# A change to a kernel

A Trainium2 kernel in raw Bass. Each change is traced through the code before it is run; then its result is given, and at the end why.

## The inputs

From the reference program:

~~~python
kernel_name = 'mk_xattn_ffn_d1_seqx_r8_50bb1d'
~~~

The reference program's inputs, by name, type and shape:

~~~text
x: float32 [64, 64, 256]
ctx_2048: float32 [64, 64, 256]
L0_xattn_q_w: float32 [256, 256]
L0_xattn_q_b: float32 [256]
L0_xattn_k_w: float32 [256, 256]
L0_xattn_k_b: float32 [256]
L0_xattn_v_w: float32 [256, 256]
L0_xattn_v_b: float32 [256]
L0_xattn_k_img_w: float32 [256, 256]
L0_xattn_k_img_b: float32 [256]
L0_xattn_v_img_w: float32 [256, 256]
L0_xattn_v_img_b: float32 [256]
L0_xattn_o_w: float32 [256, 256]
L0_xattn_o_b: float32 [256]
L0_xattn_norm_q_w: float32 [256]
L0_xattn_norm_k_w: float32 [256]
L0_xattn_norm_k_img_w: float32 [256]
L0_ffn_gate_w: float32 [8, 256]
L0_ffn_w1: float32 [8, 352, 256]
L0_ffn_w2: float32 [8, 256, 176]
~~~

## The kernel

This version passes the check below. Parts that the changes do not touch are left out, as marked.

~~~python
from contextlib import ExitStack
import numpy as np
import concourse.bass as bass
from concourse import mybir
ALU = mybir.AluOpType
ACT = mybir.ActivationFunctionType
AX = mybir.AxisListType
F32 = mybir.dt.float32
F32R = mybir.dt.float32r
F16 = mybir.dt.float16
BF16 = mybir.dt.bfloat16
I32 = mybir.dt.int32
U32 = mybir.dt.uint32
P = 128
B, L, D = 64, 64, 256
NH, HD = 16, 16
NE, FI = 8, 176
KC = D // P
NB = P // L
T = B * L
NT = T // P
NPAIR = NH // 2
NQ = NPAIR // KC
KX = D + HD
VW = HD + 1
IMG_LEN = 257
DG = D + NE
assert L <= IMG_LEN
REG = T + P
ROWS = NE * REG + P
ROW = D + 2
NSLOT = 72
RING = 12
YRING = 4
assert NSLOT * P >= 2 * T + NE * (P - 1) - P + 1 and NSLOT % RING == 0 and RING % YRING == 0
EW = 2 * KC * FI + 2 * D
FA, FB = P, FI - P
WS = NE * EW // NT
assert WS * NT == NE * EW
SKEW = 4
LAST = NT + 7
class Tile:
    def __init__(self, j, s):
        self.n = j * SKEW + s
        self.slot = s % SKEW
        self.par = s % 2
        self.quad = j + s // SKEW
        self.pair = j * 2 + s // 2
        self.live = not isinstance(j, int) or 0 <= self.n < NT
        self.twins = j * 2 + s // 2
def need(eng, sem, value):
    if isinstance(value, int) and value <= 0:
        return
    eng.wait_ge(sem, value)
def need_alone(eng, passed, sem, value):
    need(eng, sem, value)
    if not isinstance(value, int):
        eng.sem_inc(passed, 1)
def build(nc, x, ctx_t, w_proj, w_out, w_exp, w_gate, bias, norm_q, norm_k, out):
    sorted_rows = nc.dram_tensor("sorted_rows", (ROWS, ROW), F32, kind="Internal").ap()
    expert_out = nc.dram_tensor("expert_out", (2 * T, D), F32, kind="Internal").ap()
    with ExitStack() as stack:
        build_in(nc, stack, x, ctx_t, w_proj, w_out, w_exp, w_gate, bias, norm_q, norm_k, out,
                 sorted_rows, expert_out)
def build_in(nc, stack, x, ctx_t, w_proj, w_out, w_exp, w_gate, bias, norm_q, norm_k, out,
             sorted_rows, expert_out):
    def sb(name, shape, dt):
        return stack.enter_context(nc.sbuf_tensor(name, shape, dt))
    def sem(name):
        return stack.enter_context(nc.semaphore(name))
    bank = stack.enter_context(nc.psum_tensor("bank", [P, 8, 512], F32))
# ... lines 72 to 74 left out
    ones_b = sb("ones_b", [P, P], BF16)
    head_of = sb("head_of", [P, NPAIR, P], BF16)
    expert_no = sb("expert_no", [P, NE], F32)
    slot_no = sb("slot_no", [1, NSLOT], F32)
# ... lines 79 to 110 left out
    ms_eps = sb("ms_eps", [P, 2, 2], F32)
    r_qk = sb("r_qk", [P, 2, 2], F32)
    v_sb = sb("v_sb", [P, 2, 2, NPAIR, VW], F32)
    v_bd = sb("v_bd", [P, 2, NB, 2, NPAIR * VW], F32)
    qp = sb("qp", [P, 2, NQ, 2, KC, NB, L], F16)
    q_hl = sb("q_hl", [P, 2, D], F16)
    late = sb("late", [P, 4096], F32)
    qn = late[:, 0:D]
    kn = late[:, D:D + 2 * 2 * KX].rearrange("p (b x) -> p b x", b=2)
    kp = late[:, D + 4 * KX:D + 4 * KX + 4 * 2 * P].bitcast(F16).rearrange(
        "p (u n b c q l) -> p u n b c q l", u=2, n=2, b=NB, c=KC, q=2)
    neg_max = sb("neg_max", [P, 2, P], BF16)
    neg_max_t = sb("neg_max_t", [P, 2, P], BF16)
    probs = sb("probs", [P, 2, NB * NPAIR * L], F32)
    wp_f = probs[:, :, :].rearrange("p a b -> p (a b)")
    r_sum = sb("r_sum", [P, 2, NH], F32)
# ... lines 127 to 158 left out
    def words(t, pattern):
        return t.rearrange(pattern)
# ... lines 161 to 179 left out
    def flat(t):
        return t.rearrange("p q l -> p (q l)")
    def k_parts(t, part):
        return kp[:, t.par, part].rearrange("p b c q l -> p (c q) b l")
# ... lines 184 to 195 left out
    dve_setup = sem("dve_setup")
# ... lines 197 to 201 left out
    names = """ln1_stats ln1_mean ln1_veps ln1_rstd ln1_shift xn_ready x_transposed xt_h_ready xt_l_ready
        ct_h_ready ct_ready k_projected projected v_ready q_squared k_squared qk_veps qk_rstd qn_ready kn_ready
        k_transposed k_h_ready k_l_ready q_transposed q_h_ready q_l_ready max_scored max_found neg_hi_ready neg_max_ready
        neg_max_transposed neg_max_t_ready scored probs_ready weighed sum_inverted att_ready
        att_transposed at_h_ready at_l_ready o_projected x1_ready ln2_stats ln2_mean ln2_veps
        ln2_rstd row_ready row2_ready x_gate_ready logit_ready we_h_ready we_ready ids_set""".split()
    S = {n: sem(n) for n in names}
    pair_names = "tops no_ready gap_ready choice_ready e_gap_ready routed place_ready filled_new place_sel place_sum place_set weight_set1 weight_set2 weight_set3".split()
    R = {n: sem(n) for n in pair_names}
# ... lines 211 to 215 left out
    F = {n: sem(n) for n in names2}
# ... lines 217 to 220 left out
    qp_bank = bank[:, 1, :]
    kv_bank = bank[:, 2, :]
    kq_bank = bank[:, 3, :]
    score_bank = bank[:, 4:6, :].rearrange("p a b -> p (a b)")
# ... lines 225 to 228 left out
    SETUP_POOL = 21
    SETUP_POOL_FIRST = 6
    SETUP_DVE = 15
    SETUP_DVE_QK = 13
    SETUP_DVE_ONES = 8
    WQK = 2 * KC * D
    def send_pads(eng, first):
        eng.wait_ge(plan, 1)
        for e in range(first, NE, 2):
            at = eng.value_load(pad_at[0:1, e:e + 1], min_val=0, max_val=NE * REG)
            eng.dma_start(sorted_rows[bass.ds(at, P), :], pad_rows[:, :]).then_inc(pads_sent, 16)
    @block.sync
    def _(sp):
# ... lines 242 to 255 left out
        def load_ctx(t):
            need_alone(sp, sp_passed, S["ct_ready"], t.n - 1)
            sp.dma_start(ctx_in[:, t.par, :], ctx_t[bass.ds(t.n * P, P), :]).then_inc(ctx_loaded[t.par], 16)
        def load_weights(t):
            need_alone(sp, sp_passed, S["we_ready"], t.n - 1)
            sp.dma_start(we_f[:, t.par, :], w_exp[bass.ds(t.n * P, P), :]).then_inc(we_loaded[t.par], 16)
        def spread_q(t):
            need_alone(sp, sp_passed, S["q_l_ready"], t.n + 1)
            need_alone(sp, sp_passed, S["scored"], t.n - 1)
            if t.n == 0:
                sp.wait_ge(q_cleared, 1)
            for g in range(NQ):
                part = slice(g * 2 * HD, (g + 1) * 2 * HD)
                sp.dma_start(qp[part, t.par, g, :, :, :, :].rearrange("p n c b l -> p (n c b l)"),
                             q_hl[part, :, :].rearrange("p n x -> p (n x)")).then_inc(q_spread[t.par], 16)
        def spread_v(t):
            need_alone(sp, sp_passed, S["v_ready"], t.n + 1)
            need_alone(sp, sp_passed, S["weighed"], t.n - 1)
            for b in range(NB):
                for q in range(2):
                    sp.dma_start(v_bd[q * L:(q + 1) * L, t.par, b, q, :],
                                 v_sb[b * L:(b + 1) * L, t.par, q, :, :].rearrange("p g d -> p (g d)")
                                 ).then_inc(v_spread[t.par], 16)
# ... lines 279 to 298 left out
        def row_of(slot):
            return sp.value_load(slot_row[0:1, bass.ds(slot, 1)], min_val=0, max_val=NE * REG)
        def load_slot(r, at):
            sp.dma_start(hs[:, r, :], sorted_rows[bass.ds(at, P), :]).then_inc(hs_loaded[r], 16)
# ... lines 303 to 320 left out
    def _(pool):
        done = [0]
        def setup(ins):
            done[0] += 1
            ins.then_inc(pool_setup, 1)
        def after():
            pool.wait_ge(pool_setup, done[0])
        def ctx_lo(t):
            need_alone(pool, pool_passed, S["ct_h_ready"], t.n + 1)
            need_alone(pool, pool_passed, S["k_projected"], t.n - 1)
            src = ctx_in[:, t.par, :].rearrange("p (c n) -> p c n", c=KC)
            pool.tensor_tensor(ct_l[:, t.par, :, :], src, ct_h[:, t.par, :, :].bitcast(F32),
                               ALU.subtract).then_inc(S["ct_ready"], 1)
        def weights_lo(t):
            need_alone(pool, pool_passed, S["we_h_ready"], t.n + 1)
            cols = bass.ds(t.n * WS, WS)
            pool.tensor_tensor(we_l[:, cols], we_f[:, t.par, :], we_h[:, cols].bitcast(F32),
                               ALU.subtract).then_inc(S["we_ready"], 1)
        def inv_sqrt(t, out_, tmp, in_, scale, eps, ready, mid, done_):
            need_alone(pool, pool_passed, ready, t.n + 1)
            pool.tensor_scalar(tmp, in_, scale, eps, ALU.mult, ALU.add).then_inc(mid, 1)
            need_alone(pool, pool_passed, mid, t.n + 1)
            pool.tensor_tensor(out_, tmp, half_neg[:, 0:tmp.shape[1]], ALU.pow).then_inc(done_, 1)
        def ln1(t):
            need_alone(pool, pool_passed, S["xn_ready"], t.n - 1)
            inv_sqrt(t, rstd[:, t.slot, :], veps[:, t.slot, :], mean_var[:, t.par, 1:2], 1.0, 1e-5,
                     S["ln1_mean"], S["ln1_veps"], S["ln1_rstd"])
            need_alone(pool, pool_passed, S["ln1_rstd"], t.n + 1)
            pool.tensor_scalar(shift[:, t.par, :], mean_var[:, t.par, 0:1], rstd[:, t.slot, :], -1.0, ALU.mult, ALU.mult
                               ).then_inc(S["ln1_shift"], 1)
        def qk_rms(t):
            need_alone(pool, pool_passed, S["qn_ready"], t.n - 1)
            need_alone(pool, pool_passed, S["kn_ready"], t.n - 1)
            need_alone(pool, pool_passed, S["q_squared"], t.n + 1)
            inv_sqrt(t, r_qk[:, t.par, :], ms_eps[:, t.par, :], sumsq[:, t.par, :], 1.0 / D, 1e-6,
                     S["k_squared"], S["qk_veps"], S["qk_rstd"])
        def ln2(t):
            need_alone(pool, pool_passed, S["row_ready"], t.n - 1)
            inv_sqrt(t, rstd2[:, t.slot, :], veps2[:, t.par, :], mean_var2[:, t.par, 1:2], 1.0, 1e-5,
                     S["ln2_mean"], S["ln2_veps"], S["ln2_rstd"])
        def weights(a, b, pp):
            need_alone(pool, pool_passed, R["e_gap_ready"], (a.pair + 1) * 2)
            need_alone(pool, pool_passed, S["row2_ready"], b.n + 1)
            w = row[:, :, a.slot:a.slot + 2, D + 1:D + 2].rearrange("p k m d -> p k (m d)")
            pool.tensor_scalar(one_e[:, :], e_gap[:, pp, :], 1.0, 1.0, ALU.mult, ALU.add).then_inc(R["weight_set1"], 1)
            need_alone(pool, pool_passed, R["weight_set1"], a.pair + 1)
            pool.tensor_tensor(w[:, 0, :], one_e[:, :], one_neg[:, :], ALU.pow).then_inc(R["weight_set2"], 1)
            need_alone(pool, pool_passed, R["weight_set2"], a.pair + 1)
            pool.tensor_tensor(w[:, 1, :], e_gap[:, pp, :], w[:, 0, :], ALU.mult).then_inc(R["weight_set3"], 1)
        def set_ids(t):
            need_alone(pool, pool_passed, S["row2_ready"], t.n + 1)
            pool.tensor_copy(row[:, :, t.slot, D:D + 1].bitcast(I32), result_row[:, :, bass.ds(t.n, 1)]
                             ).then_inc(S["ids_set"], 1)
        def send(t, k):
            need_alone(pool, pool_passed, S["ids_set"], t.n + 1)
            need_alone(pool, pool_passed, R["place_set"], t.pair + 1)
            need_alone(pool, pool_passed, R["weight_set3"], t.pair + 1)
            pool.indirect_dma_start(
                sorted_rows, bass.IndirectOffsetOnAxis(ap=place_i[:, t.slot // 2, k, t.par:t.par + 1], axis=0),
                row[:, k, t.slot, :], None, bounds_check=ROWS - 1, oob_is_err=False
            ).then_inc(row_sent[k][t.slot], 16)
        def turn(j, s):
            if Tile(j, s + 1).live:
                ctx_lo(Tile(j, s + 1))
            if Tile(j, s - 7).live:
                send(Tile(j, s - 7), 1)
            if Tile(j, s).live:
                qk_rms(Tile(j, s))
            if s % 2 == 0 and Tile(j, s - 6).live:
                weights(Tile(j, s - 6), Tile(j, s - 5), (s - 6) // 2 % 2)
            if Tile(j, s - 6).live:
                set_ids(Tile(j, s - 6))
                send(Tile(j, s - 6), 0)
            if Tile(j, s - 3).live:
                ln2(Tile(j, s - 3))
            if Tile(j, s + 2).live:
                ln1(Tile(j, s + 2))
            if Tile(j, s).live:
                weights_lo(Tile(j, s))
        setup(pool.memset(ident[:, :], 0.0))
        setup(pool.memset(half_neg[:, :], -0.5))
        setup(pool.memset(one_neg[:, :], -1.0))
        setup(pool.iota(zero_one[:, 1:2], [[0, 1]], base=0, channel_multiplier=1,
                        allow_small_or_imprecise_dtypes=True))
        pool.wait_ge(pool_setup, 1)
        setup(pool.affine_select(out=ident[:, :], in_=ident[:, :], compare_op=ALU.not_equal, fill=1.0,
                                 base=0, pattern=[[-1, P]], channel_multiplier=1))
        setup(pool.memset(ones_b[:, :], 1.0))
        assert done[0] == SETUP_POOL_FIRST, done[0]
        setup(pool.memset(below[:, :], 0.0))
        setup(pool.memset(head_of[:, :, :], 0.0))
        setup(pool.memset(upto[:, :, :], 1.0))
        after()
        setup(pool.affine_select(out=below[:, :], in_=below[:, :], compare_op=ALU.is_ge, fill=1.0,
                                 base=0, pattern=[[-1, P]], channel_multiplier=1))
        setup(pool.affine_select(out=upto[:, :, :], in_=upto[:, :, :], compare_op=ALU.is_ge, fill=0.0,
                                 base=0, pattern=[[1, NE], [-1, NE]], channel_multiplier=0))
        ln1(Tile(0, 0))
        ln1(Tile(0, 1))
        ctx_lo(Tile(0, 0))
        for base in (0, -NH):
            after()
            v = head_of[0:2 * NH, :, :].rearrange("r g (q m) -> r g q m", q=2)
            setup(pool.affine_select(out=v, in_=v, compare_op=ALU.not_equal, fill=1.0, base=base,
                                     pattern=[[-2, NPAIR], [-1, 2], [0, L]], channel_multiplier=1))
        setup(pool.tensor_copy(ident_b[:, :], ident[:, :]))
        setup(pool.iota(expert_no[:, :], [[1, NE]], base=0, channel_multiplier=0,
                        allow_small_or_imprecise_dtypes=True))
        setup(pool.iota(slot_no[:, :], [[1, NSLOT]], base=0, channel_multiplier=0,
                        allow_small_or_imprecise_dtypes=True))
        setup(pool.iota(filled[:, :], [[REG, NE]], base=0, channel_multiplier=0,
                        allow_small_or_imprecise_dtypes=True))
        setup(pool.iota(region_no[:, :], [[REG, NE]], base=0, channel_multiplier=0,
                        allow_small_or_imprecise_dtypes=True))
        setup(pool.iota(result_row[:, :, :], [[1, 2], [2, NT]], base=0, channel_multiplier=2 * NT))
        setup(pool.memset(pad_rows[:, :], 0.0))
        after()
        setup(pool.iota(pad_rows[:, D:D + 1].bitcast(I32), [[0, 1]], base=2 * T, channel_multiplier=1))
        assert done[0] == SETUP_POOL, done[0]
        pool.memset(qp[:, :, :, :, :, :, :].rearrange("p u g n c b l -> p (u g n c b l)").bitcast(F32), 0.0
                    ).then_inc(q_cleared, 1)
        turns_sp(pool, turn)
        def send_y(j, r):
            need_alone(pool, pool_passed, F["y_ready"], j * RING + r + 1)
            pool.indirect_dma_start(
                expert_out, bass.IndirectOffsetOnAxis(ap=hs[:, r, D:D + 1].bitcast(U32), axis=0),
                y_sb[:, r % YRING, :], None, bounds_check=2 * T - 1, oob_is_err=False
            ).then_inc(y_sent[r % YRING], 16)
        for j in range(NSLOT // RING):
# ... lines 450 to 452 left out
    def _(act):
        def xt_hi(t):
            act.wait_ge(S["x_transposed"], t.n + 1)
            need(act, S["projected"], t.n - 1)
            act.copy(xt_h[:, t.par, :, :], tr_bank[:, 0:D].rearrange("p (c n) -> p c n", c=KC)
                     ).then_inc(S["xt_h_ready"], 1)
        def ln1_norm(t):
            act.wait_ge(S["ln1_shift"], t.n + 1)
            need(act, S["x_transposed"], t.n - 1)
            act.activation(xn[:, t.par, :], x1[:, t.at, :], ACT.Identity, bias=shift[:, t.par, :],
                           scale=rstd[:, t.slot, :]).then_inc(S["xn_ready"], 1)
        def k_hi(t):
            act.wait_ge(S["k_transposed"], t.n + 1)
            need(act, S["scored"], t.n - 1)
            act.copy(k_parts(t, 0), kq_bank.rearrange("p (x b l) -> p x b l", b=NB, l=L)
                     ).then_inc(S["k_h_ready"], 1)
        def q_hi(t):
            act.wait_ge(S["q_transposed"], t.n + 1)
            if t.n >= 1:
                act.wait_ge(q_spread[1 - t.par], (t.n + 1) // 2 * 16 * NQ)
            act.copy(q_hl[:, 0, :], kq_bank[:, 0:D]).then_inc(S["q_h_ready"], 1)
        def ctx_hi(t):
            act.wait_ge(ctx_loaded[t.par], (t.twins + 1) * 16)
            need(act, S["k_projected"], t.n - 1)
            act.copy(ct_h[:, t.par, :, :], ctx_in[:, t.par, :].rearrange("p (c n) -> p c n", c=KC)
                     ).then_inc(S["ct_h_ready"], 1)
        def weights_hi(t):
            act.wait_ge(we_loaded[t.par], (t.twins + 1) * 16)
            act.copy(we_h[:, bass.ds(t.n * WS, WS)], we_f[:, t.par, :]).then_inc(S["we_h_ready"], 1)
        def row_copy(t):
            act.wait_ge(S["row_ready"], t.n + 1)
            if t.quads_ok:
                act.wait_ge(row_sent[1][t.slot], t.quad * 16)
            act.copy(row[:, 1, t.slot, 0:D], row[:, 0, t.slot, 0:D]).then_inc(S["row2_ready"], 1)
        def neg_max_rows(t):
            act.wait_ge(S["neg_max_transposed"], t.n + 1)
            need(act, S["scored"], t.n - 1)
            act.copy(neg_max_t[:, t.par, :], mo_bank[:, 0:P // 2].bitcast(BF16)
                     ).then_inc(S["neg_max_t_ready"], 1)
        def k_square(t):
            act.wait_ge(S["k_projected"], t.n + 1)
            need(act, S["k_squared"], t.n)
            need(act, S["qk_veps"], t.n - 1)
            act.activation(square[:, 1, :], kv_bank[:, 0:D], ACT.Square,
                           accum_out=sumsq[:, t.par, 1:2]).then_inc(S["k_squared"], 1)
        def q_square(t):
            act.wait_ge(S["projected"], t.n + 1)
            need(act, S["q_squared"], t.n)
            act.activation(square[:, 0, :], qp_bank[:, 0:D], ACT.Square,
                           accum_out=sumsq[:, t.par, 0:1]).then_inc(S["q_squared"], 1)
        def v_copy(t):
            act.wait_ge(S["k_projected"], t.n + 1)
            if t.twins_ok:
                act.wait_ge(v_spread[t.par], t.twins * 64)
            else:
                act.wait_ge(dve_setup, SETUP_DVE)
            act.copy(v_sb[:, t.par, :, :, 0:HD],
                     kv_bank[:, D:2 * D].rearrange("p (q g d) -> p q g d", q=2, g=NPAIR)
                     ).then_inc(S["v_ready"], 1)
        def att_hi(t):
            act.wait_ge(S["att_transposed"], t.n + 1)
            need(act, S["o_projected"], t.n - 1)
            act.copy(at_h[:, t.par, :, :], av_bank[:, 0:D].rearrange("p (c n) -> p c n", c=KC)
                     ).then_inc(S["at_h_ready"], 1)
        def softmax_exp(t):
            act.wait_ge(S["scored"], t.n + 1)
            need(act, S["weighed"], t.n - 1)
            act.activation(probs[:, t.par, :], score_bank, ACT.Exp).then_inc(S["probs_ready"], 1)
        def k_scale(t):
            act.wait_ge(S["qk_rstd"], t.n + 1)
            need(act, S["k_transposed"], t.n - 1)
            dst = kn[:, t.par, :].rearrange("p (q x) -> p q x", q=2)[:, :, 0:D].rearrange(
                "p q (g r d) -> p q g r d", g=NPAIR, r=2)[:, :, :, 0, :]
            act.activation(dst, kv_bank[:, 0:D].rearrange("p (g q d) -> p q g d", g=NPAIR, q=2), ACT.Copy,
                           scale=r_qk[:, t.par, 1:2]).then_inc(S["kn_ready"], 1)
        def gap_exp(a, b, pp):
            act.wait_ge(R["gap_ready"], a.pair + 1)
            act.wait_ge(S["ln2_rstd"], b.n + 1)
            for m, t in enumerate((a, b)):
                act.activation(e_gap[:, pp, m:m + 1], gap[:, pp, m:m + 1], ACT.Exp, scale=rstd2[:, t.slot, :]
                               ).then_inc(R["e_gap_ready"], 1)
        def turn(j, s):
            def tile(lag):
                t = Tile(j, s - lag)
                static = isinstance(j, int)
                t.twins_ok = not static or t.n >= 2
                t.quads_ok = not static or t.n >= 4
                t.at = t.n if static else bass.ds(t.n, 1)
                return t
            if tile(1).live:
                k_hi(tile(1))
            if tile(0).live:
                xt_hi(tile(0))
            if tile(-1).live:
                ln1_norm(tile(-1))
            if tile(-1).live:
                ctx_hi(tile(-1))
            if tile(1).live:
                q_hi(tile(1))
            if tile(2).live:
                neg_max_rows(tile(2))
            if tile(0).live:
                k_square(tile(0))
            if tile(0).live:
                q_square(tile(0))
            if tile(3).live:
                att_hi(tile(3))
            if tile(0).live:
                v_copy(tile(0))
            if tile(0).live:
                weights_hi(tile(0))
                k_scale(tile(0))
            if tile(2).live:
                softmax_exp(tile(2))
            if tile(4).live:
                row_copy(tile(4))
            if s % 2 == 1 and tile(5).live:
                gap_exp(tile(5), tile(4), (s - 5) // 2 % 2)
        def split_hi(n):
            act.wait_ge(w_loaded[n], 16)
            act.copy(wp_h[:, 2 * n:2 * n + 2, :, 0:D], wp_f[:, n * WQK:(n + 1) * WQK].rearrange(
                "p (m c n) -> p m c n", m=2, c=KC)).then_inc(w_hi_ready, 1)
        t = Tile(0, 0)
        t.at = 0
        split_hi(0)
        ctx_hi(t)
        act.wait_ge(bias_loaded, 16)
        act.wait_ge(bias_cleared, 1)
        act.copy(bias_hl[0:2, :, 0:D], bias_f).then_inc(bias_parts_ready, 1)
        act.wait_ge(pool_setup, SETUP_POOL_FIRST)
        act.activation(bias_f, bias_f, ACT.Copy, scale=zero_one[:, 1:2]).then_inc(bias_parts_ready, 1)
        ln1_norm(t)
        split_hi(1)
        turns_sp(act, turn)
        send_pads(act, 1)
        def hst_hi(m, p):
            act.wait_ge(F["h2_transposed"], m + 1)
            need(act, F["gate_up"], m - 1)
            act.copy(hst_h[:, p, :, :], bank[:, p, 0:D].rearrange("p (c n) -> p c n", c=KC)
                     ).then_inc(F["h2_h_ready"], 1)
        def silu(m, p):
            act.wait_ge(F["gate_up"], m + 1)
            need(act, F["act_ready"], m - 1)
            act.activation(silu_g[:, p, :], bank[:, 2 + p, 0:FI], ACT.Silu).then_inc(F["silu_ready"], 1)
        def au_hi(m, p):
            act.wait_ge(F["act_transposed"], m + 1)
            need(act, F["y_done"], m - 1)
            act.copy(au_h[:, p, :, :], bank[:, 4 + p, 0:2 * P].rearrange("p (n m) -> p n m", n=2)
                     ).then_inc(F["au_h_ready"], 1)
        def y_copy(m, r, reuse, q):
            act.wait_ge(F["y_done"], m + 1)
            if reuse is not None:
                act.wait_ge(y_sent[r], reuse)
            act.copy(y_sb[:, r, :], bank[:, 6 + q, 0:D]).then_inc(F["y_ready"], 1)
        def turn2(j, r, static):
            i = j * RING + r
            if not static or i < NSLOT:
                hst_hi(i, r % 2)
            if not static or 0 <= i - 1 < NSLOT:
                silu(i - 1, (r - 1) % 2)
            if not static or 0 <= i - 2 < NSLOT:
                au_hi(i - 2, r % 2)
            if not static or 0 <= i - 3 < NSLOT:
                m = i - 3
                turnsback = (j * (RING // YRING) + (r - 3) // YRING) * 16
                y_copy(m, (r - 3) % YRING, turnsback if not static or m >= YRING else None, (r - 3) % 2)
        slots(act, turn2)
        ov = out.rearrange("(t p) d -> p t d", p=P)
# ... lines 621 to 624 left out
    def _(dve):
        done = [0]
        def setup(ins):
            done[0] += 1
            ins.then_inc(dve_setup, 1)
        def after():
            dve.wait_ge(dve_setup, done[0])
# ... lines 632 to 644 left out
        def centre_gate():
            dve.wait_ge(gate_w_loaded, 16)
            dve.wait_ge(mean_ready, 1)
            dve.tensor_tensor(gate_c[:, :, :], gate_w, mo_bank[:, mean_cols].unsqueeze(1).to_broadcast([P, KC, NE]),
                              ALU.subtract).then_inc(gate_centred, 1)
            dve.wait_ge(gate_centred, 1)
            for c in range(KC):
                dve.tensor_scalar(gate_b[:, c, :], gate_c[:, c, :], o_bias[:, c:c + 1], float(D), ALU.mult, ALU.mult
                                  ).then_inc(gate_centred, 1)
            split_gate(0, gate_c[:, :, :])
        def split_gate(m, w):
            setup(dve.tensor_copy(wp_h[:, m, :, gate_cols], w))
            after()
            setup(dve.tensor_tensor(wp_l[:, m, :, gate_cols], w, wp_h[:, m, :, gate_cols].bitcast(F32), ALU.subtract))
        def fold_gate():
            dve.wait_ge(fold_ready, 1)
            o_gate, o_hl = mo_bank[0:2, o_cols], bias_hl[0:2, 3, gate_cols]
            dve.tensor_scalar(gate_o[:, :], o_gate, zero_one[:, 1:2], None, ALU.mult).then_inc(gate_done, 1)
            dve.tensor_copy(o_hl, o_gate).then_inc(gate_done, 1)
            fold = mo_bank[:, fold_cols].rearrange("p (c e) -> p c e", c=KC)
            dve.tensor_copy(wp_h[:, 3, :, gate_cols], fold).then_inc(gate_done, 1)
            dve.wait_ge(gate_done, 3)
            dve.scalar_tensor_tensor(o_hl, o_hl.bitcast(F32), zero_one[:, 0:1], gate_o[:, :], ALU.mult, ALU.add
                                     ).then_inc(gate_done, 1)
            dve.tensor_tensor(wp_l[:, 3, :, gate_cols], fold, wp_h[:, 3, :, gate_cols].bitcast(F32), ALU.subtract
                              ).then_inc(gate_done, 1)
        def split_lo(n):
            dve.wait_ge(w_hi_ready, n + 1)
            setup(dve.tensor_tensor(wp_l[:, 2 * n:2 * n + 2, :, 0:D],
                                    wp_f[:, n * WQK:(n + 1) * WQK].rearrange("p (m c n) -> p m c n", m=2, c=KC),
                                    wp_h[:, 2 * n:2 * n + 2, :, 0:D].bitcast(F32), ALU.subtract))
        def split_biases():
            dve.wait_ge(pool_setup, SETUP_POOL_FIRST)
            setup(dve.tensor_scalar(zero_one[:, 0:1], zero_one[:, 1:2], -2.0, 1.0, ALU.mult, ALU.add))
            after()
            dve.wait_ge(bias_parts_ready, 2)
            setup(dve.scalar_tensor_tensor(bias_h4, bias_h4.bitcast(F32), zero_one[:, 0:1], bias_f, ALU.mult, ALU.add))
        def join_norms():
            dve.wait_ge(norms_loaded, 32)
            setup(dve.scalar_tensor_tensor(qk_norm[:, :], qk_norm[:, :], HD ** -0.5, k_norm, ALU.mult, ALU.mult))
        def ln1_stats(t, loaded):
            if loaded is not None:
                dve.wait_ge(loaded, 32 if loaded is x_rest else 16)
            dve.bn_stats(stats[:, t.par, :], x1[:, t.at, :]).then_inc(S["ln1_stats"], 1)
        def ln1_mean(t):
            need(dve, S["xn_ready"], t.n - 1)
            need_alone(dve, dve_passed, S["ln1_stats"], t.n + 1)
            dve.bn_aggr(mean_var[:, t.par, :], stats[:, t.par, :]).then_inc(S["ln1_mean"], 1)
        def xt_lo(t):
            dve.wait_ge(S["xt_h_ready"], t.n + 1)
            need(dve, S["projected"], t.n - 1)
            dve.tensor_tensor(xt_l[:, t.par, :, :], tr_bank[:, 0:D].rearrange("p (c n) -> p c n", c=KC),
                              xt_h[:, t.par, :, :].bitcast(F32), ALU.subtract).then_inc(S["xt_l_ready"], 1)
        def k_lo(t):
            dve.wait_ge(S["k_h_ready"], t.n + 1)
            need(dve, S["scored"], t.n - 1)
            dve.tensor_tensor(k_parts(t, 1), kq_bank.rearrange("p (x b l) -> p x b l", b=NB, l=L), k_parts(t, 0), ALU.subtract).then_inc(S["k_l_ready"], 1)
        def q_lo(t):
            dve.wait_ge(S["q_h_ready"], t.n + 1)
            dve.tensor_tensor(q_hl[:, 1, :], kq_bank[:, 0:D], q_hl[:, 0, :], ALU.subtract
                              ).then_inc(S["q_l_ready"], 1)
        def find_max(t):
            dve.wait_ge(S["max_scored"], t.n + 1)
            dve.tensor_reduce(row_max, score_bank.rearrange("p (h k) -> p h k", h=NH),
                              AX.X, ALU.max).then_inc(S["max_found"], 1)
        def neg_max_hi(t):
            dve.wait_ge(S["max_found"], t.n + 1)
            need(dve, S["neg_max_transposed"], t.n - 1)
            dve.tensor_scalar(neg_max[:, t.par, 0:NH], row_max, -1.0, None, ALU.mult
                              ).then_inc(S["neg_hi_ready"], 1)
        def neg_max_lo(t):
            dve.wait_ge(S["neg_hi_ready"], t.n + 1)
            dve.scalar_tensor_tensor(neg_max[:, t.par, NH:2 * NH], row_max, -1.0,
                                     neg_max[:, t.par, 0:NH], ALU.mult, ALU.subtract
                                     ).then_inc(S["neg_max_ready"], 1)
        def invert_sums(t):
            dve.wait_ge(S["weighed"], t.n + 1)
            v = av_bank[:, 0:NH * VW].rearrange("p (h d) -> p h d", h=NH)
            dve.reciprocal(r_sum[:, t.par, :], v[:, :, HD:VW].rearrange("p h d -> p (h d)")).then_inc(S["sum_inverted"], 1)
        def normalise(t):
            v = av_bank[:, 0:NH * VW].rearrange("p (h d) -> p h d", h=NH)
            dve.wait_ge(S["sum_inverted"], t.n + 1)
            need(dve, S["att_transposed"], t.n - 1)
            dve.tensor_tensor(att[:, t.par, :, :], v[:, :, 0:HD],
                              r_sum[:, t.par, :].unsqueeze(2).to_broadcast([P, NH, HD]), ALU.mult
                              ).then_inc(S["att_ready"], 1)
        def att_lo(t):
            dve.wait_ge(S["at_h_ready"], t.n + 1)
            need(dve, S["o_projected"], t.n - 1)
            dve.tensor_tensor(at_l[:, t.par, :, :], av_bank[:, 0:D].rearrange("p (c n) -> p c n", c=KC),
                              at_h[:, t.par, :, :].bitcast(F32), ALU.subtract).then_inc(S["at_l_ready"], 1)
        def q_scale(t):
            dve.wait_ge(S["qk_rstd"], t.n + 1)
            need(dve, S["q_transposed"], t.n)
            dve.scalar_tensor_tensor(qn, qp_bank[:, 0:D], r_qk[:, t.par, 0:1], qk_norm[:, :], ALU.mult, ALU.mult).then_inc(S["qn_ready"], 1)
        def gate_of_x(t):
            dve.wait_ge(S["q_squared"], t.n + 1)
            dve.tensor_scalar(x_gate[:, t.slot, :], qp_bank[:, gate_cols], veps[:, t.slot, :], rstd[:, t.slot, :],
                              ALU.mult, ALU.mult).then_inc(S["x_gate_ready"], 1)
        def residual(t):
            dve.wait_ge(S["o_projected"], t.n + 1)
            dve.tensor_tensor(x1[:, t.at, :], mo_bank[:, 0:D], x1[:, t.at, :], ALU.add).then_inc(S["x1_ready"], 1)
            dve.tensor_tensor(logit[:, t.par, :], mo_bank[:, gate_cols], x_gate[:, t.slot, :], ALU.add
                              ).then_inc(S["logit_ready"], 1)
            need_alone(dve, dve_passed, S["x1_ready"], t.n + 1)
            dve.bn_stats(stats2[:, t.par, :], x1[:, t.at, :]).then_inc(S["ln2_stats"], 1)
            need(dve, S["row_ready"], t.n - 1)
            need_alone(dve, dve_passed, S["ln2_stats"], t.n + 1)
            dve.bn_aggr(mean_var2[:, t.par, :], stats2[:, t.par, :]).then_inc(S["ln2_mean"], 1)
        def ln2_norm(t):
            dve.wait_ge(S["ln2_rstd"], t.n + 1)
            if t.quads_ok:
                dve.wait_ge(row_sent[0][t.slot], t.quad * 16)
            dve.tensor_scalar(row[:, 0, t.slot, 0:D], x1[:, t.at, :], mean_var2[:, t.par, 0:1], rstd2[:, t.slot, :],
                              ALU.subtract, ALU.mult).then_inc(S["row_ready"], 1)
        def choose(a, b, pp):
            if a.first:
                dve.wait_ge(pool_setup, SETUP_POOL)
            need_alone(dve, dve_passed, S["logit_ready"], b.n + 1)
            for m in range(2):
                dve.max(top8[:, m, :], logit[:, m, :]).then_inc(R["tops"], 1)
            need_alone(dve, dve_passed, R["tops"], (a.pair + 1) * 2)
            for m in range(2):
                dve.max_index(top8_no[:, m, :], top8[:, m, :], logit[:, m, :]).then_inc(R["no_ready"], 1)
            dve.tensor_tensor(gap[:, pp, :], top8[:, :, 1], top8[:, :, 0], ALU.subtract).then_inc(R["gap_ready"], 1)
            dve.wait_ge(R["no_ready"], a.pair * 3 + 2)
            dve.tensor_copy(top_no[:, :, :], top8_no[:, :, 0:2]).then_inc(R["no_ready"], 1)
            dve.wait_ge(R["no_ready"], a.pair * 3 + 3)
            for k in range(2):
                dve.tensor_tensor(chosen[:, pp, k, :, :], expert_no[:, :].unsqueeze(1).to_broadcast([P, 2, NE]),
                                  top_no[:, :, k:k + 1].to_broadcast([P, 2, NE]), ALU.is_equal
                                  ).then_inc(R["choice_ready"], 1)
            dve.wait_ge(R["choice_ready"], a.pair * 3 + 2)
            dve.tensor_tensor(chosen_b[:, pp, :, :], chosen[:, pp, 0, :, :], chosen[:, pp, 1, :, :], ALU.add
                              ).then_inc(R["choice_ready"], 1)
        def route(a, b, pp):
            dve.wait_ge(R["routed"], a.pair + 1)
            counts = tr_bank[:, count_cols]
            dve.tensor_tensor(place[:, :, :], counts[:, 0:2 * NE].rearrange("p (m e) -> p m e", m=2),
                              filled[:, :].unsqueeze(1).to_broadcast([P, 2, NE]), ALU.add
                              ).then_inc(R["place_ready"], 1)
            dve.wait_ge(R["place_ready"], a.pair + 1)
            dve.tensor_tensor(filled[:, :], filled[:, :], counts[:, 2 * NE:3 * NE], ALU.add
                              ).then_inc(R["filled_new"], 1)
            dve.tensor_tensor(place_of[:, :, :, :], chosen[:, pp, :, :, :],
                              place[:, :, :].unsqueeze(1).to_broadcast([P, 2, 2, NE]), ALU.mult
                              ).then_inc(R["place_sel"], 1)
            dve.wait_ge(R["place_sel"], a.pair + 1)
            dve.tensor_reduce(place_f[:, :, :], place_of[:, :, :, :], AX.X, ALU.add).then_inc(R["place_sum"], 1)
            dve.wait_ge(R["place_sum"], a.pair + 1)
            if a.sent is not None:
                for sent in row_sent:
                    dve.wait_ge(sent[a.slot], a.sent)
                    dve.wait_ge(sent[b.slot], a.sent)
            dve.tensor_copy(place_i[:, pp, :, :], place_f[:, :, :]).then_inc(R["place_set"], 1)
        def turn(j, s):
            def tile(lag):
                t = Tile(j, s - lag)
                static = isinstance(j, int)
                t.twins_ok = not static or t.n >= 2
                t.quads_ok = not static or t.n >= 4
                t.at = t.n if static else bass.ds(t.n, 1)
                t.sent = t.quad * 16 if t.quads_ok else None
                return t
            ahead = tile(-2) if tile(-2).live else None
            if tile(1).live:
                k_lo(tile(1))
            if tile(0).live:
                xt_lo(tile(0))
            if isinstance(j, int) and j == s == 0:
                rest_of_setup()
            if tile(2).live:
                find_max(tile(2))
                neg_max_hi(tile(2))
            if tile(3).live:
                invert_sums(tile(3))
            if tile(2).live:
                neg_max_lo(tile(2))
            if tile(1).live:
                q_lo(tile(1))
            if tile(3).live:
                normalise(tile(3))
            if ahead:
                n = j * SKEW + s + 2 if isinstance(j, int) else None
                ln1_stats(ahead, {2: x_second, 8: x_third, 9: x_rest}.get(n))
                ln1_mean(ahead)
            if tile(4).live:
                ln2_norm(tile(4))
            if tile(3).live:
                att_lo(tile(3))
            if s % 2 == 1 and tile(5).live:
                a = tile(5)
                a.first = isinstance(j, int) and a.n == 0
                choose(a, tile(4), (s - 5) // 2 % 2)
            if s % 2 == 0 and tile(6).live:
                route(tile(6), tile(5), (s - 6) // 2 % 2)
            if isinstance(j, int) and j == s == 0:
                fold_gate()
            if tile(0).live:
                gate_of_x(tile(0))
                q_scale(tile(0))
            if tile(3).live:
                residual(tile(3))
        for n in range(2):
            t = Tile(0, n)
            t.at = n
            ln1_stats(t, x_first)
            ln1_mean(t)
        centre_gate()
        split_lo(0)
        split_biases()
        assert done[0] == SETUP_DVE_QK, done[0]
        def rest_of_setup():
            join_norms()
            split_lo(1)
            assert done[0] == SETUP_DVE, done[0]
        turns_sp(dve, turn)
        steps = [0]
        def step(ins):
            steps[0] += 1
            ins.then_inc(plan, 1)
        def stepped():
            dve.wait_ge(plan, steps[0])
        dve.wait_ge(R["filled_new"], NT // 2)
        step(dve.tensor_copy(pad_at[:, :], filled[0:1, :]))
        dve.wait_ge(S["weighed"], NT)
        step(dve.memset(act_u[:, :, FI:2 * P], 0.0))
        step(dve.scalar_tensor_tensor(count_i[:, :], filled[0:1, :], float(P - 1), region_no[:, :],
                                      ALU.add, ALU.subtract))
        stepped()
        step(dve.tensor_scalar(tiles_i[:, :], count_i[:, :], 7, None, ALU.arith_shift_right))
        stepped()
        step(dve.tensor_copy(tiles[:, :], tiles_i[:, :]))
        stepped()
        step(dve.tensor_tensor(cum_of[:, :, :], upto[:, :, :], tiles[:, :].unsqueeze(1).to_broadcast([1, NE, NE]),
                               ALU.mult))
        step(dve.tensor_scalar(cum[:, 1, :], tiles[:, :], -float(P), float(REG), ALU.mult, ALU.add))
        stepped()
        step(dve.tensor_reduce(cum[:, 0, :], cum_of[:, :, :], AX.X, ALU.add))
        stepped()
        step(dve.tensor_tensor(past[:, :, :], slot_no[:, :].unsqueeze(2).to_broadcast([1, NSLOT, NE]),
                               cum[:, 0, :].unsqueeze(1).to_broadcast([1, NSLOT, NE]), ALU.is_ge))
        stepped()
        step(dve.tensor_tensor(past_n[:, :, :], past[:, :, :],
                               cum[:, 1, :].unsqueeze(1).to_broadcast([1, NSLOT, NE]), ALU.mult))
        step(dve.tensor_reduce(slot_e[:, 0, :], past[:, :, :], AX.X, ALU.add))
        stepped()
        step(dve.tensor_reduce(slot_e[:, 1, :], past_n[:, :, :], AX.X, ALU.add))
        step(dve.tensor_scalar(slot_w[:, :], slot_e[:, 0, :], float(NE - 1), float(EW), ALU.min, ALU.mult))
        stepped()
        step(dve.scalar_tensor_tensor(slot_e[:, 2, :], slot_no[:, :], float(P), slot_e[:, 1, :], ALU.mult, ALU.add))
        stepped()
        step(dve.tensor_scalar(slot_row[:, :], slot_e[:, 2, :], float(NE * REG), None, ALU.min))
        assert steps[0] == PLAN, steps[0]
        def hst_lo(m, p):
            dve.wait_ge(F["h2_h_ready"], m + 1)
            need(dve, F["gate_up"], m - 1)
            dve.tensor_tensor(hst_l[:, p, :, :], bank[:, p, 0:D].rearrange("p (c n) -> p c n", c=KC),
                              hst_h[:, p, :, :].bitcast(F32), ALU.subtract).then_inc(F["h2_l_ready"], 1)
        def gate_mult(m, p, r):
            dve.wait_ge(F["silu_ready"], m + 1)
            need(dve, F["act_transposed"], m - 1)
            weight = hs[:, r, D + 1:D + 2]
            dve.scalar_tensor_tensor(act_u[:, p, 0:FA], silu_g[:, p, 0:FA], weight, bank[:, 2 + p, FI:FI + FA],
                                     ALU.mult, ALU.mult)
            twice = [P, 2, FB]
            dve.scalar_tensor_tensor(act_u[:, p, P:2 * P].rearrange("p (u n) -> p u n", u=2)[:, :, 0:FB],
                                     silu_g[:, p, FA:FI].unsqueeze(1).to_broadcast(twice), weight,
                                     bank[:, 2 + p, FI + FA:2 * FI].unsqueeze(1).to_broadcast(twice),
                                     ALU.mult, ALU.mult).then_inc(F["act_ready"], 1)
        def au_lo(m, p):
            dve.wait_ge(F["au_h_ready"], m + 1)
            need(dve, F["y_done"], m - 1)
            low = slice(P // 2, P)
            dve.tensor_tensor(au_l[:, p, 0, :], bank[:, 4 + p, 0:P], au_h[:, p, 0, :].bitcast(F32), ALU.subtract)
            dve.tensor_tensor(au_h[low, p, 1, :], bank[low, 4 + p, P:2 * P], au_h[low, p, 1, :].bitcast(F32), ALU.subtract
                              ).then_inc(F["au_l_ready"], 1)
        def turn2(j, r, static):
            i = j * RING + r
            if not static or i < NSLOT:
                hst_lo(i, r % 2)
            if not static or 0 <= i - 1 < NSLOT:
                gate_mult(i - 1, (r - 1) % 2, (r - 1) % RING)
            if not static or 0 <= i - 2 < NSLOT:
                au_lo(i - 2, r % 2)
# ... lines 930 to 937 left out
    def _(pe):
        pe.wait_ge(pool_setup, SETUP_POOL_FIRST)
        QM, KM, VM, OM = range(4)
        def three(dst, a_h, a_l, b_h, b_l, start, stop):
            pe.matmul(dst, a_h, b_h, start=start, stop=False)
            pe.matmul(dst, a_h, b_l, start=False, stop=False)
            return pe.matmul(dst, a_l, b_h, start=False, stop=stop)
        def project(dst, a_h, a_l, m, cols):
            for c in range(KC):
                three(dst, a_h[:, c, :], a_l[:, c, :], wp_h[:, m, c, 0:cols], wp_l[:, m, c, 0:cols], c == 0, False)
            return pe.matmul(dst, ones_row[:, :], bias_hl[:, m, 0:cols], start=False, stop=True)
        def tr_x(t):
            pe.wait_ge(S["xn_ready"], t.n + 1)
            need(pe, S["xt_l_ready"], t.n)
            if t.slot % 2 == 1:
                need(pe, R["filled_new"], t.pair - 2)
                need(pe, R["place_ready"], t.pair - 2)
            for c in range(KC):
                ins = pe.transpose(tr_bank[:, c * P:(c + 1) * P], xn[:, t.par, c * P:(c + 1) * P], ident[:, :])
            ins.then_inc(S["x_transposed"], 1)
        def tr_k(t):
            pe.wait_ge(S["kn_ready"], t.n + 1)
            need(pe, S["q_l_ready"], t.n)
            for c in range(KC):
                for q in range(2):
                    at = (c * 2 + q) * P
                    ins = pe.transpose(kq_bank[:, at:at + P], kn[:, t.par, q * D + c * P:q * D + (c + 1) * P], ident[:, :])
            ins.then_inc(S["k_transposed"], 1)
        def tr_q(t):
            pe.wait_ge(S["qn_ready"], t.n + 1)
            pe.wait_ge(S["k_l_ready"], t.n + 1)
            for c in range(KC):
                ins = pe.transpose(kq_bank[:, c * P:(c + 1) * P], qn[:, c * P:(c + 1) * P], ident[:, :])
            ins.then_inc(S["q_transposed"], 1)
# ... lines 972 to 985 left out
        def weigh(t):
            pe.wait_ge(S["probs_ready"], t.n + 1)
            pe.wait_ge(v_spread[t.par], (t.twins + 1) * 64)
            need(pe, S["at_l_ready"], t.n)
            for g in range(NPAIR):
                for b in range(NB):
                    at = (b * NPAIR + g) * L
                    ins = pe.matmul(av_bank[b * L:(b + 1) * L, g * 2 * VW:(g + 1) * 2 * VW],
                                    probs[:, t.par, at:at + L],
                                    v_bd[:, t.par, b, :, g * VW:(g + 1) * VW], start=True, stop=True)
            ins.then_inc(S["weighed"], 1)
        def project_kv(t):
            pe.wait_ge(S["ct_ready"], t.n + 1)
            need(pe, S["kn_ready"], t.n)
            need(pe, S["v_ready"], t.n)
            if t.first:
                pe.wait_ge(dve_setup, SETUP_DVE)
            project(kv_bank[:, 0:2 * D].rearrange("p (m d) -> p m d", m=2), ct_h[:, t.par], ct_l[:, t.par],
                    slice(KM, VM + 1), D).then_inc(S["k_projected"], 1)
        def project_q(t):
            need(pe, S["qn_ready"], t.n)
            need(pe, S["x_gate_ready"], t.n)
            if t.first:
                pe.wait_ge(dve_setup, SETUP_DVE_QK)
            pe.wait_ge(S["xt_h_ready"], t.n + 1)
            pe.wait_ge(S["xt_l_ready"], t.n + 1)
            project(qp_bank[:, 0:DG], xt_h[:, t.par], xt_l[:, t.par], QM, DG).then_inc(S["projected"], 1)
        def tr_max(t):
            pe.wait_ge(S["neg_max_ready"], t.n + 1)
            need(pe, S["x1_ready"], t.n - 1)
            need(pe, S["logit_ready"], t.n - 1)
            if t.first:
                pe.wait_ge(gate_done, 5)
            pe.transpose(mo_bank[:, 0:P // 2].bitcast(BF16), neg_max[:, t.par, :], ident_b[:, :]
                         ).then_inc(S["neg_max_transposed"], 1)
        def tr_att(t):
            pe.wait_ge(S["att_ready"], t.n + 1)
            for c in range(KC):
                ins = pe.transpose(av_bank[:, c * P:(c + 1) * P],
                                   att[:, t.par, c * 8:(c + 1) * 8, :].rearrange("p h d -> p (h d)"), ident[:, :])
            ins.then_inc(S["att_transposed"], 1)
        def score(t):
# ... lines 1028 to 1030 left out
            for b in range(NB):
                for c in range(KC):
                    dst = score_bank[:, (b * KC + c) * NQ * L:(b * KC + c + 1) * NQ * L]
                    k_h, k_l = (flat(kp[:, t.par, n, b, c, :, :]) for n in range(2))
                    q_h, q_l = (qp[:, t.par, :, n, c, b, :] for n in range(2))
                    pe.matmul(dst, k_h, q_h, start=True, stop=False)
                    pe.matmul(dst, k_h, q_l, start=False, stop=False)
                    pe.matmul(dst, k_l, q_h, start=False, stop=False)
                    for gh in range(NQ // 2):
                        ins = pe.matmul(dst[:, gh * P:(gh + 1) * P], head_of[:, (b * KC + c) * NQ // 2 + gh, :],
                                        neg_max_t[:, t.par, :], start=False, stop=gh == NQ // 2 - 1)
            ins.then_inc(S["scored"], 1)
        def project_out(t):
            pe.wait_ge(S["at_h_ready"], t.n + 1)
            pe.wait_ge(S["at_l_ready"], t.n + 1)
            if t.max_read is not None:
                pe.wait_ge(S["neg_max_t_ready"], t.max_read)
            project(mo_bank[:, 0:DG], at_h[:, t.par], at_l[:, t.par], OM, DG).then_inc(S["o_projected"], 1)
        def gate_mean():
            pe.wait_ge(gate_w_loaded, 16)
            pe.wait_ge(dve_setup, SETUP_DVE_ONES)
            for c in range(KC):
                ins = pe.matmul(mo_bank[:, mean_cols], ones_row_f[:, :], gate_w[:, c, :], start=c == 0, stop=c == KC - 1)
            ins.then_inc(mean_ready, 1)
        def gate_fold():
            pe.wait_ge(wo_loaded, 16)
            pe.wait_ge(gate_centred, 1 + KC)
            fold = mo_bank[:, fold_cols]
            for c in range(KC):
                for n in range(KC):
                    pe.matmul(fold[:, c * NE:(c + 1) * NE], wo_in[:, n, c * P:(c + 1) * P], gate_c[:, n, :],
                              start=n == 0, stop=n == KC - 1)
            for n in range(KC):
                ins = pe.matmul(mo_bank[:, o_cols], ones_row_f[:, :], gate_b[:, n, :], start=n == 0, stop=n == KC - 1)
            ins.then_inc(fold_ready, 1)
# ... lines 1066 to 1080 left out
            def tile(lag):
                return Tile(j, s - lag)
            def seen(value):
                return min(value, NT) if static else value
# ... lines 1085 to 1126 left out
        def tr_hs(m, p, j, r):
            pe.wait_ge(hs_loaded[r], (j + 1) * 16)
            for c in range(KC):
                ins = pe.transpose(bank[:, p, c * P:(c + 1) * P], hs[:, r, c * P:(c + 1) * P], ident[:, :])
            ins.then_inc(F["h2_transposed"], 1)
        def weights_of(m):
            return pe.value_load(slot_w[0:1, bass.ds(m, 1)], min_val=0, max_val=(NE - 1) * EW)
        def gate_up(m, p, w):
            pe.wait_ge(F["h2_l_ready"], m + 1)
            for c in range(KC):
                w_h, w_l = (t[:, c * 2 * FI:][:, bass.ds(w, 2 * FI)] for t in (we_h, we_l))
                ins = three(bank[:, 2 + p, 0:2 * FI], hst_h[:, p, c, :], hst_l[:, p, c, :], w_h, w_l, c == 0, c == KC - 1)
            ins.then_inc(F["gate_up"], 1)
        def tr_act(m, p):
            pe.wait_ge(F["act_ready"], m + 1)
            pe.transpose(bank[:, 4 + p, 0:P], act_u[:, p, 0:P], ident[:, :])
            pe.transpose(bank[:, 4 + p, P:2 * P], act_u[:, p, P:2 * P], ident[:, :]).then_inc(F["act_transposed"], 1)
        def down(m, p, w, last):
            pe.wait_ge(F["au_l_ready"], m + 1)
            if last:
                pe.wait_ge(F["y_ready"], m - 1)
            (w_h, w_l), (v_h, v_l) = ([t[:, 2 * KC * FI + n * D:][:, bass.ds(w, D)] for t in (we_h, we_l)] for n in range(2))
            y = bank[:, 6 + p, 0:D]
            three(y, au_h[:, p, 0, :], au_l[:, p, 0, :], w_h, w_l, True, False)
            pe.matmul(y, au_h[:, p, 1, :], v_h, start=False, stop=False)
            pe.matmul(y, au_h[:, p, 1, :], v_l, start=False, stop=True).then_inc(F["y_done"], 1)
# ... lines 1153 to 1172 left out
PLAN = 15
def turns_sp(eng, turn):
    for i in range(LAST):
        turn(i // SKEW, i % SKEW)
def slots(eng, turn):
    for i in range(NSLOT + 3):
        turn(i // RING, i % RING, True)
def kernel(**inputs):
    import concourse.bacc as bacc
    from concourse.bass_utils import run_bass_kernel_spmd
    def get(name):
        return np.ascontiguousarray(inputs[name])
    def weight(name):
        return get(name).T.reshape(KC, P, D).transpose(1, 0, 2)
    v_order = np.arange(D).reshape(NPAIR, 2, HD).transpose(1, 0, 2).reshape(D)
    w_v = weight("L0_xattn_v_img_w")[:, :, v_order]
    w_proj = np.stack([weight("L0_xattn_q_w"), weight("L0_xattn_k_img_w"), w_v, weight("L0_xattn_o_w")], 1)
# ... lines 1190 to 1214 left out
    args = [nc.dram_tensor(n, a.shape, mybir.dt.from_np(a.dtype), kind="ExternalInput").ap()
            for n, a in arrays.items()]
    out = nc.dram_tensor("out", (T, D), F32, kind="ExternalOutput").ap()
# ... lines 1218 to 1221 left out
~~~

## The check

Each version is built for the chip and then run in the instruction-level simulator with its race detector on. The run must end, and the outputs must be finite and agree with the reference within bounds. A version can fail by a data race, a semaphore race, a deadlock, NaN or inf, wrong values, a read of memory that it has not written, or a refusal by the build. The simulator fills memory that was never written with NaN and refuses most reads of bytes that still belong to an earlier tile.

## Change 1, to the kernel above

~~~diff
--- before.py
+++ after.py
@@ -386,6 +386,8 @@
                 send(Tile(j, s - 7), 1)
             if Tile(j, s).live:
                 qk_rms(Tile(j, s))
+            if Tile(j, s + 2).live:
+                ln1(Tile(j, s + 2))
             if s % 2 == 0 and Tile(j, s - 6).live:
                 weights(Tile(j, s - 6), Tile(j, s - 5), (s - 6) // 2 % 2)
             if Tile(j, s - 6).live:
@@ -393,8 +395,6 @@
                 send(Tile(j, s - 6), 0)
             if Tile(j, s - 3).live:
                 ln2(Tile(j, s - 3))
-            if Tile(j, s + 2).live:
-                ln1(Tile(j, s + 2))
             if Tile(j, s).live:
                 weights_lo(Tile(j, s))
         setup(pool.memset(ident[:, :], 0.0))
@@ -518,13 +518,6 @@
             act.wait_ge(S["scored"], t.n + 1)
             need(act, S["weighed"], t.n - 1)
             act.activation(probs[:, t.par, :], score_bank, ACT.Exp).then_inc(S["probs_ready"], 1)
-        def k_scale(t):
-            act.wait_ge(S["qk_rstd"], t.n + 1)
-            need(act, S["k_transposed"], t.n - 1)
-            dst = kn[:, t.par, :].rearrange("p (q x) -> p q x", q=2)[:, :, 0:D].rearrange(
-                "p q (g r d) -> p q g r d", g=NPAIR, r=2)[:, :, :, 0, :]
-            act.activation(dst, kv_bank[:, 0:D].rearrange("p (g q d) -> p q g d", g=NPAIR, q=2), ACT.Copy,
-                           scale=r_qk[:, t.par, 1:2]).then_inc(S["kn_ready"], 1)
         def gap_exp(a, b, pp):
             act.wait_ge(R["gap_ready"], a.pair + 1)
             act.wait_ge(S["ln2_rstd"], b.n + 1)
@@ -561,7 +554,6 @@
                 v_copy(tile(0))
             if tile(0).live:
                 weights_hi(tile(0))
-                k_scale(tile(0))
             if tile(2).live:
                 softmax_exp(tile(2))
             if tile(4).live:
@@ -733,6 +725,14 @@
             need(dve, S["o_projected"], t.n - 1)
             dve.tensor_tensor(at_l[:, t.par, :, :], av_bank[:, 0:D].rearrange("p (c n) -> p c n", c=KC),
                               at_h[:, t.par, :, :].bitcast(F32), ALU.subtract).then_inc(S["at_l_ready"], 1)
+        def k_scale(t):
+            dve.wait_ge(S["qk_rstd"], t.n + 1)
+            dve.wait_ge(S["v_ready"], t.n + 1)
+            need(dve, S["k_transposed"], t.n - 1)
+            dst = kn[:, t.par, :].rearrange("p (q x) -> p q x", q=2)[:, :, 0:D].rearrange(
+                "p q (g r d) -> p q g r d", g=NPAIR, r=2)[:, :, :, 0, :]
+            dve.tensor_scalar(dst, kv_bank[:, 0:D].rearrange("p (g q d) -> p q g d", g=NPAIR, q=2),
+                              r_qk[:, t.par, 1:2], None, ALU.mult).then_inc(S["kn_ready"], 1)
         def q_scale(t):
             dve.wait_ge(S["qk_rstd"], t.n + 1)
             need(dve, S["q_transposed"], t.n)
@@ -842,6 +842,7 @@
                 fold_gate()
             if tile(0).live:
                 gate_of_x(tile(0))
+                k_scale(tile(0))
                 q_scale(tile(0))
             if tile(3).live:
                 residual(tile(3))
~~~

### Trace

1. The diff, hunk by hunk.
- Pool `turn`: `ln1(Tile(j, s + 2))` moves ahead of `weights`, `set_ids`, `send(.., 0)`, `ln2`. Touches `rstd`, `veps`, `shift`, `mean_var`, `ln1_mean`, `xn_ready`.
- ACT `k_scale` and its call are removed, with waits `qk_rstd` n+1 and `k_transposed` n-1.
- DVE gains `k_scale`: reads `kv_bank` (bank 2) and `r_qk`, writes `kn`, increments `kn_ready`; adds wait `v_ready` n+1.
- DVE `turn` calls it between `gate_of_x` and `q_scale`.

2. Write i = 4j+s. Does the earlier `ln1(i+2)` deadlock? It waits `xn_ready >= i+1` and `ln1_mean >= i+3`. ACT `ln1_norm(i)` runs in ACT turn i-1 (prologue for tile 0), earlier than Pool turn i. DVE issues `ln1_mean(ahead)` in turn i, after `k_lo(i-1)`, `xt_lo(i)`, `find_max(i-2)`, `invert_sums(i-3)`, `q_lo(i-1)`, `normalise(i-3)`. None of these waits directly on `ln2_rstd`, `weight_set3`, `ids_set` or `row_sent`. The first such DVE wait is `ln2_norm(i-4)`, after `ln1_mean`, needing `ln2(i-4)` from Pool turn i-1.

3. Indirectly through ACT: `row_copy(i-5)` in turn i-1 needs `row_ready` i-4 (DVE turn i-1) and `row_sent[1]` of tile i-9, sent in Pool turn i-2. `gap_exp` in odd turn i-1 waits `ln2_rstd` of tile i-5, Pool turn i-2. The steps that `ln1` overtakes feed DVE turn i+1 (`ln2_norm(i-3)`), ACT turn i+1 (`gap_exp`) and later. No printed wait leads from them to `ln1_mean(i+2)`. PE `turn` is left out; printed PE waits on Pool are `ct_ready` and setup only.

4. Does the earlier `ln1` overwrite live data? It writes `veps`/`rstd` slot (i+2)%4, last holding tile i-2, read by ACT `ln1_norm(i-2)` and DVE `gate_of_x(i-2)`. The first is covered by `xn_ready >= i+1`. For the second: `qk_rms(i)` still stands directly ahead and waits `q_squared >= i+1`; `q_square(i)` waits `projected >= i+1`; `project_q(i)` has `need(pe, S["x_gate_ready"], t.n)`. At i=2, slot 0: `x_gate_ready >= 2` covers tile 0. At i=29, tile 31, slot 3: covers tile 27. For i=0,1 the slots 2, 3 are fresh.

5. `shift[:, par]` held tile i, read by `ln1_norm(i)`, which raises `xn_ready` to i+1; `need_alone(pool, ..., S["xn_ready"], t.n - 1)` with t.n=i+2 is exactly i+1. `mean_var[par]` is overwritten by DVE `ln1_mean(i+4)` only after `xn_ready >= i+3`, which follows `ln1_shift` of tile i+2. `ln2` uses `rstd2`, `veps2`, `mean_var2`, so the swap shares no buffer that either of them writes.

6. Bank 2 readers. The Trainium skill, "PSUM — Partial Sum Buffer", states that two engines on one bank and quadrant collide, reads against reads included. ACT reads bank 2 in `k_square(n)` and `v_copy(n)`. `k_square` is behind `qk_rstd >= n+1` (via `k_squared`, `qk_veps`). `v_copy` reads columns 256:512 of the same bank; the new `dve.wait_ge(S["v_ready"], t.n + 1)` orders it. PE's write precedes both through `k_projected`. The next write, `project_kv(n+1)`, waits `kn_ready >= n+1` and `v_ready >= n+1`; ACT's reads for n+1 follow it. At n=0 the values are 1; at n=31, 32.

7. Can the `v_ready` wait deadlock? `v_copy(n)` sits in ACT turn n after `att_hi(n-3)`, which needs `normalise(n-3)`, earlier in DVE turn n. It waits `dve_setup >= 15` for n<2, given by `rest_of_setup()` early in DVE turn 0, and `v_spread` of tile n-2 otherwise. ACT no longer blocks on `qk_rstd` there. `k_transposed >= n-1` is `tr_k(n-2)`, already implied by `k_lo(n-1)` at the head of DVE turn n. `kn_ready` now comes after `route` and `gate_of_x`, but `qn_ready(n)`, just behind it, already gated `tr_q(n)` from the same place; whatever DVE needed to reach that point from PE could not lie behind `tr_k(n)` unless PE's left-out order placed it between; DVE turn n needs only `q_squared(n)`, which precedes `qk_rstd(n)` and so `kn_ready(n)` in both versions.

8. `kn` and `r_qk`. `kn[:, par]` is read by `tr_k(n-2)`, closed by `need(dve, S["k_transposed"], t.n - 1)`. `r_qk[par]` is rewritten by `qk_rms(n+2)` after `kn_ready >= n+1`; one increment per tile, now solely from DVE. `kn` is `late[256:1344]`, `qn` is `late[0:256]`, `kp` starts at 1344: no overlap with neighbour `q_scale`. The zero gaps of `kn` are cleared in left-out setup lines; the first write and `tr_k(0)` now come no earlier, and DVE turn 0 has passed setup waits. ACT's later work lost its `qk_rstd` wait: `softmax_exp`, `row_copy`, `gap_exp` carry their own.

9. Operands. One PSUM tensor input, an fp32 SBUF pointer scalar `[P,1]`, fp32 SBUF output. Both patterns are `[128, 2, 8, 16]`, three free dims, as many as `place_of` in `route`. `fold_gate` uses the form pointer, `None`, `ALU.mult` from PSUM. The product equals `ACT.Copy` with scale.

10. No printed line yields a race or a cycle. The riskiest new access is DVE's read of bank 2 beside ACT's `v_copy`, closed by `dve.wait_ge(S["v_ready"], t.n + 1)`. Residual doubt lies in the left-out PE and SP order and the clearing of `kn`. The version is expected to pass.

Verdict before the run: it passes the check (chance of passing: 80 in 100).

### Result

The version passed the check. It also gave the right result on a Trainium2 chip.

## Why change 1 passed

A near version failed with a data race:

~~~text
PsumBankConflict: PSUM bank conflict (core 0): DVE READ(bank) and the earlier Activation READ(bank) both use PSUM bank 2, partitions 0-31, and nothing orders them: the earlier instruction is Activation instruction #12 and engine DVE is only synchronized with Activation instructions through #11.
Prior Instruction I-3398 : ACT TensorCopy wait:S[dve_setup]>=15 out=[dt.float32@v_sb_set:[[544, 128], [17, 16], [1, 16]]] in=[dt.float32@bank_set+1280:[[4096, 128], [1, 256]]]  update:S[v_ready]++1
[cut]
~~~

From that version to this one:

~~~diff
--- before.py
+++ after.py
@@ -728,4 +728,5 @@
         def k_scale(t):
             dve.wait_ge(S["qk_rstd"], t.n + 1)
+            dve.wait_ge(S["v_ready"], t.n + 1)
             need(dve, S["k_transposed"], t.n - 1)
             dst = kn[:, t.par, :].rearrange("p (q x) -> p q x", q=2)[:, :, 0:D].rearrange(
~~~

The weak place is PSUM bank 2. `kv_bank = bank[:, 2, :]` was read only by ScalarE among the printed readers: `k_square`, `v_copy`, `k_scale`, in one queue. Moving `k_scale` to VectorE makes a second engine read that bank in the attention loop. The rule comes from the Trainium skill, "PSUM — Partial Sum Buffer": two engines on one bank and quadrant collide, read against read included, even on disjoint columns. The message applies the same rule.

`qk_rstd >= t.n + 1` orders the DVE read only behind `k_square` and `q_square`, through `k_squared`, `q_squared` and `qk_veps`. `v_copy` is issued after both, so that chain does not cover it. The added `dve.wait_ge(S["v_ready"], t.n + 1)` does.

The near version lacks exactly that line. Its message names the earlier instruction: a ScalarE copy into `v_sb_set` from `bank_set+1280`, which is 2·512 + 256, the V columns of bank 2, updating `v_ready`. Its wait `dve_setup >= 15` marks tile 0 or 1. DVE was synchronized through #11, and the copy is #12; counting the printed ScalarE instructions from `split_hi(0)`, the eleventh is `q_square` and the twelfth `v_copy` of tile 0. The DVE instruction is cut from the message; `k_scale` is the only printed DVE reader of `kv_bank`, and the one line that differs stands in it.

The earlier `ln1` stays safe because `qk_rms` precedes it: `q_squared`, `projected`, then `need(pe, S["x_gate_ready"], t.n)` cover `gate_of_x`, the old DVE reader of the `veps`/`rstd` slot; the wait on `xn_ready` in `ln1` covers the ScalarE reader, `ln1_norm`.

The trace in hindsight. Step 6 decided it: it named the read-against-read rule on bank 2 and the `v_ready` wait, the very line the near version lacks. Step 7 is false in "DVE turn n needs only `q_squared(n)`": before `k_scale` that turn also waits on `xt_h_ready` n+1, `at_h_ready` n-2, `routed` and others. Step 7 also has "implied by `k_lo(n-1)`", true, since `k_h_ready` n follows `k_transposed` n. Steps 3 and 7 rested on the left-out PE `turn`, step 8 on the unseen clearing of `kn`. Step 8's "now come no earlier" does not follow from the printed waits: the old `k_scale` stood behind `weights_hi` and its `we_loaded` wait, and the new one does not. The pass, with the right result on the chip, settles the deadlock and clearing doubts for this input.

To carry over. When a PSUM read moves from ScalarE to VectorE, list every other ScalarE reader of that bank and quadrant, whatever its columns, and check that a semaphore wait orders each of them against the moved read; queue order no longer covers them.
